# A change to a kernel

A Trainium2 kernel in raw Bass. Each change is traced through the code before it is run; then its result is given, and at the end why.

## The inputs

From the reference program:

~~~python
kernel_name = 'mk_seq_postln_d4_jaxref_r8_6b11e8'
~~~

The reference program's inputs, by name, type and shape:

~~~text
L0_attn_x: float32 [4, 512, 128]
L0_attn_time_decay: float32 [128, 1]
L0_attn_time_first: float32 [128, 1]
L0_attn_time_mix: float32 [1, 1, 128]
L0_attn_Wk: float32 [128, 128]
L0_attn_Wv: float32 [128, 128]
L0_attn_Wr: float32 [128, 128]
L0_attn_Wo: float32 [128, 128]
L0_ffn_W: float32 [8, 128, 128]
L0_ffn_b: float32 [8, 128]
L0_ffn_logits: float32 [8]
L0_ffn_u: float32 [8]
L1_attn_Wq: float32 [8, 8]
L1_attn_Wk: float32 [8, 8]
L1_attn_Wv: float32 [8, 8]
L1_attn_W_out: float32 [128, 128]
L1_attn_b_out: float32 [128]
L1_ffn_gate_w: float32 [8, 128]
L1_ffn_gate_b: float32 [8]
L1_ffn_w1: float32 [8, 128, 176]
L1_ffn_b1: float32 [8, 176]
L1_ffn_w3: float32 [8, 128, 176]
L1_ffn_b3: float32 [8, 176]
L1_ffn_w2: float32 [8, 176, 128]
L1_ffn_b2: float32 [8, 128]
L1_ffn_sw1: float32 [128, 176]
L1_ffn_sb1: float32 [176]
L1_ffn_sw3: float32 [128, 176]
L1_ffn_sb3: float32 [176]
L1_ffn_sw2: float32 [176, 128]
L1_ffn_sb2: float32 [128]
L2_attn_wq: float32 [128, 128]
L2_attn_wk: float32 [128, 128]
L2_attn_wv: float32 [128, 128]
L2_attn_wo: float32 [128, 128]
L2_ffn_ln1_w: float32 [128]
L2_ffn_ln2_w: float32 [128]
L2_ffn_wqkv: float32 [192, 128]
L2_ffn_wo: float32 [128, 128]
L2_ffn_gate_w: float32 [8, 128]
L2_ffn_w13: float32 [8, 512, 128]
L2_ffn_w2: float32 [8, 128, 256]
L3_attn_Wq: float32 [128, 128]
L3_attn_bq: float32 [128]
L3_attn_Wk: float32 [128, 32]
L3_attn_bk: float32 [32]
L3_attn_Wv: float32 [128, 32]
L3_attn_bv: float32 [32]
L3_attn_Wo: float32 [128, 128]
L3_attn_bo: float32 [128]
L3_attn_slopes: float32 [16]
L3_ffn_ln1_g: float32 [128]
L3_ffn_ln1_b: float32 [128]
L3_ffn_w1: float32 [512, 128]
L3_ffn_b1: float32 [512]
L3_ffn_ln2_g: float32 [512]
L3_ffn_ln2_b: float32 [512]
L3_ffn_w2: float32 [128, 512]
L3_ffn_b2: float32 [128]
~~~

## The kernel

This version passes the check below. Parts that the changes do not touch are left out, as marked.

~~~python
from contextlib import ExitStack
import numpy as np
import concourse.bass as bass
from concourse import mybir
F32 = mybir.dt.float32
BF16 = mybir.dt.bfloat16
ALU = mybir.AluOpType
ACT = mybir.ActivationFunctionType
AX_X = mybir.AxisListType.X
AX_XY = mybir.AxisListType.XY
P = 128
NB = 4
T = 512
NT = T // P
H = 16
HD = P // H
GH = 4
NG = H // GH
# ... lines 19 to 35 left out
NORM_BASE = [sum(NB * len(NORMS[q]) for q in range(p)) for p in range(9)]
LAYERS = [
    dict(phase=L1_ATTN, kv=H, scale=P ** -0.5, causal=False, rope=None, alibi=False),
    dict(phase=L2_ATTN, kv=H, scale=HD ** -0.5, causal=True, rope=0, alibi=False),
    dict(phase=L2_GQA, kv=NG, scale=HD ** -0.5, causal=True, rope=1, alibi=False),
    dict(phase=L3_ATTN, kv=NG, scale=1.0, causal=True, rope=None, alibi=True),
]
PREP_USES = [5 if c["rope"] is not None else 3 for c in LAYERS]
PREP_BASE = [sum(NB * n for n in PREP_USES[:i]) for i in range(4)]
CHAINS = [(0,), (1, 2), (3,)]
# ... lines 46 to 50 left out
ITEM_BASE = [sum(NB * NG * n for n in NI[:i]) for i in range(4)]
# ... lines 52 to 59 left out
def neighbours(L, b, g):
    chain = next(c for c in CHAINS if L in c)
    at = chain.index(L)
    before = chain[at - 1] if at else None
    after = chain[at + 1] if at + 1 < len(chain) else None
    is_first, is_last = isinstance(b, int) and b == 0, isinstance(b, int) and b == NB - 1
    last_block = None if is_first and before is None else (before, NB - 1) if is_first else (L, b - 1)
    next_block = None if is_last and after is None else (after, 0) if is_last else (L, b + 1)
    prev = (L, b, g - 1) if g else last_block and (*last_block, NG - 1)
    follow = (L, b, g + 1) if g < NG - 1 else next_block and (*next_block, 0)
    ahead = (L, b, g + 2) if g < 2 else next_block and (*next_block, g - 2)
    return prev, follow, ahead, next_block if g == 0 else None, last_block
# ... lines 72 to 78 left out
PE_PREP = {True: {0: 0, 2: 1, 4: 2, 6: 3, 8: 4}, False: {0: 0, 2: 1, 4: 2}}
DVE_PREP = {True: {0: 0, 2: 1, 4: 2, 6: 3}, False: {5: 2}}
ACT_PREP = {True: {0: ["xts"], 4: ["q0"], 6: ["q1"], 8: ["v", "k0"], 9: ["k1"]},
# ... lines 82 to 93 stand in the diff
BEFORE = {L1_MOE: 0, L2_MOE: 2}
MOE_CHUNKS = {L1_MOE: 13, L2_MOE: 16}
MOE_BASE = {L1_MOE: 0, L2_MOE: NB * 13}
# ... lines 97 to 129 left out
def is_first(b):
    return isinstance(b, int) and b == 0
def is_last(b):
    return isinstance(b, int) and b == NB - 1
def back(p, c, m):
# ... lines 135 to 141 stand in the diff
    eng.wait_ge(sem, count)
def build(nc, d):
    ctx = ExitStack()
    with ctx:
        def sb(name, shape, dt=F32):
            return ctx.enter_context(nc.sbuf_tensor(name, shape, dt))
        def sem(name):
            return ctx.enter_context(nc.semaphore(name))
# ... lines 150 to 178 left out
        QS = sb("QS", [P, H, T], BF16)
        KS = sb("KS", [P, H, T], BF16)
# ... lines 181 to 189 left out
        VA = sb("VA", [P, NT, H, VW])
        PT = [sb(f"PT{i}", [P, GH, T]) for i in range(2)]
        M = [sb(f"M{i}", [P, NT * GH]) for i in range(2)]
        MR = sb("MR", [P, NT * GH])
        MS = [sb(f"MS{i}", [P, NT, PARTS, GH], BF16) for i in range(2)]
        MSB = [sb(f"MSB{i}", [PARTS * GH, T], BF16) for i in range(2)]
# ... lines 196 to 201 stand in the diff
        slope_p = sb("slope_p", [H, PARTS], BF16)
        slope_w = sb("slope_w", [H, PARTS, T], BF16)
        YB = sb("YB", [P, NT, P])
# ... lines 205 to 240 left out
        qt0 = S1[0]
        LD_1 = 16 * (4 + 3 * H + 4)
        ld_c, ld_w0 = sem("load_first"), sem("load_l0_weights")
# ... lines 244 to 250 stand in the diff
            "act_z", "dve_z", "dve_sel", "pool_xm0", "dve_xm", "pe_kvr", "dve_km", "act_ke", "dve_rwkv"))
        c0a, c0b, sg_ready = sem("act_cols0"), sem("dve_cols0"), sem("act_sigmoid")
        kv_ready, wkv_ready, gated = sem("dve_kv"), sem("dve_wkv"), sem("pool_gated")
        (proj_ready, prep_evac, parts_ready, parts_stored, v_placed, s_ready, max_done, m_split, mt_ready, m_evac,
         st_ready, exp_done, pv_done, o_evac, ot_ready, o_normed, ao_ready, ao_evac, xts_ready, alibi_rows) = (sem(n) for n in (
# ... lines 256 to 261 stand in the diff
        stack_landed = [sem(f"dma_stack{g}") for g in range(NG)]
        shift_landed = [sem(f"dma_shift{i}") for i in range(2)]
        (lg_ready, gm_ready, ge_ready, gw_ready, gt_ready, gt_evac, rwb_ready, ab_ready, a_evac, u_ready, s1_ready,
         h_ready, yc_done) = (sem(n) for n in (
             "pe_logits", "dve_gmax", "act_gexp", "dve_gates", "pe_gates_t", "act_gates_t", "pool_rwb", "pe_ab", "act_a", "dve_u",
             "act_silu", "dve_h", "pe_chunk"))
        gates_placed, summed = sem("pool_gates"), sem("dve_summed")
        (qs_ready, qm_ready, fu_ready, fb_ready, fg_ready, fv_ready, fr_ready, fn_ready, ft_ready, ft_evac) = (sem(n) for n in (
# ... lines 270 to 275 stand in the diff
            return CC[0:rows, C_COLS[name][0] + i:C_COLS[name][0] + i + 1]
        def rc(name):
            return RC[:, R_COLS[name][0]:R_COLS[name][1]]
        def blk(t, b):
            return t[:, b * T:(b + 1) * T] if isinstance(b, int) else t[:, bass.ds(b * T, T)]
# ... lines 281 to 293 left out
        def U(L, b, g):
            return (b + NB * L) * NG + g
        def half(L, b, g):
            return (b + NB * L) * 2 + g // 2
        def item(L, b, g, i=0):
            return (b * NG + g) * NI[L] + (ITEM_BASE[L] + i)
        def sequence(L, unit, Fori):
            for g in range(NG):
                unit(L, 0, g)
            with Fori(1, NB - 1) as b:
                for g in range(NG):
                    unit(L, b, g)
            for g in range(NG):
                unit(L, NB - 1, g)
        def xt_bank(p, b):
            here = p in (L1_ATTN, L2_ATTN, L2_GQA, L3_ATTN) and not (is_last(b) and p != L2_ATTN)
            return bank[6] if here else bank[7]
        def prep_bank(L, b, what):
            if isinstance(b, int) and b == 0 and starts_chain(L):
# ... lines 313 to 318 left out
        def starts_chain(L):
            return any(L == c[0] for c in CHAINS)
        def ends_chain(L):
            return any(L == c[-1] for c in CHAINS)
# ... lines 323 to 328 left out
        def kv_slot(L, g, j):
            return g if LAYERS[L]["kv"] == NG else g * GH + j
        @block.sync
        def _(sp):
# ... lines 333 to 347 left out
            for i, n in enumerate(("l1_wq", "l1_wk", "l1_wv")):
                for h in range(H):
                    sp.dma_start(WQKV1[h * HD:(h + 1) * HD, i, h * HD:(h + 1) * HD], d[n]).then_inc(ld_1, 16)
# ... lines 351 to 355 left out
            sp.dma_start(MW3[:, 0:13 * P], d["m1_w3"]).then_inc(ld_m1, 16)
            sp.dma_start(MW2[:, 0:13, :], d["m1_w2"]).then_inc(ld_m1, 16)
            sp.dma_start(MB2[:, :], d["m1_b2"]).then_inc(ld_m1, 16)
# ... lines 359 to 364 stand in the diff
                for g in range(NG):
                    at_least(sp, stack_landed[g], B * 32)
                at_least(sp, parts_ready, B * 2 + 1)
                for j in range(PARTS):
                    sp.dma_start(bass.AP(tensor=scr_q, offset=j * T, ap=[[9 * T, P], [3 * T, 3], [1, T]]),
                                 PQ[:, :, :]).then_inc(parts_stored, 16)
                at_least(sp, parts_ready, B * 2 + 2)
# ... lines 372 to 379 stand in the diff
                    else:
                        sp.wait_ge(st_ready, item(L, b - 1, g, NI[L]))
                sp.dma_start(QS[0:STACK, g * GH:(g + 1) * GH, :],
                             bass.AP(tensor=scr_q, offset=g * GH * STACK * T, ap=[[T, STACK], [STACK * T, GH], [1, T]])
                             ).then_inc(stack_landed[g], 16)
                n = GH if LAYERS[L]["kv"] == H else 1
                sp.dma_start(KS[0:STACK, g * n:(g + 1) * n, :],
                             bass.AP(tensor=scr_k, offset=g * n * STACK * T, ap=[[T, STACK], [STACK * T, n], [1, T]])
                             ).then_inc(stack_landed[g], 16)
            def load_shift(L, b, g):
                at_least(sp, m_evac, U(L, b, g) + 1)
# ... lines 391 to 396 stand in the diff
                    sp.wait_ge(st_ready, ITEM_BASE[L])
                    for i in range(PARTS):
# ... lines 399 to 401 left out
                    sp.dma_start(KS[STACK:STACK + ALIBI, 0:NG, :], d["kpos"]).then_inc(alibi_rows, 16)
                if starts_chain(L):
                    store_parts(L, 0)
                    for g in range(3):
                        load_stack(L, 0, g)
                    load_shift(L, 0, 0)
                def unit(L, b, g):
# ... lines 409 to 421 stand in the diff
            sp.wait_ge(xt_evac, 4 * (L1_MOE + 1))
            sp.dma_start(MW1[:, :], d["m2_w1"]).then_inc(ld_m2, 16)
# ... lines 424 to 427 left out
            with sp.Fori(0, NB) as b:
                sp.wait_ge(normed, b + 4 * LAST + 1)
                sp.dma_start(d["out"][bass.ds(b, 1)].rearrange("a (t p) c -> p (a t) c", p=P), N1[:, :, :]).then_inc(out_done, 16)
            sp.wait_ge(out_done, 16 * NB)
        @block.gpsimd
        def _(pool):
            g = nc.gpsimd
            def wait(sem, count):
                at_least(pool, sem, count)
                if not isinstance(count, int):
                    pool.sem_inc(pool_passed, 1)
# ... lines 439 to 444 left out
            def shifted(b):
                at_least(pool, xm_ready, b)
                if not isinstance(b, int):
                    pool.sem_inc(pool_passed, 1)
                xs = XTP[:, b, 0:T] if isinstance(b, int) else XTP[:, bass.ds(b, 1), 0:T].rearrange("p a b -> p (a b)")
                g.tensor_tensor(XM0, xs, cols0[:, 0:1].to_broadcast([P, T]), ALU.mult).then_inc(xm0_ready, 1)
# ... lines 451 to 456 left out
            g.memset(VA[:, :, :, HD:HD + 1], 1.0)
            g.memset(RWT[:, :], 0.0).then_inc(pool_const, 1)
            pool.drain()
            def rstd(idx, eps):
                wait(var_ready, idx + 1)
                g.tensor_scalar(VE[:, :], MS2[:, :], eps, 1.0, ALU.add, ALU.mult)
                pool.drain()
                g.tensor_tensor(RSTD[:, :], VE[:, :], neg_half[:, :], ALU.pow).then_inc(rstd_ready, 1)
            def post_root(p, b):
                n0 = norm_index(p, b)
                if p == L2_GQA:
                    wait(var_ready, n0 + 1)
                    g.tensor_copy(blk(X1, b), YB[:, :, :].rearrange("p a b -> p (a b)")).then_inc(x_saved, 1)
                rstd(n0, LN_EPS)
            def post_save(p, b):
# ... lines 472 to 475 left out
                wait(normed, pi + 1) if len(NORMS[p]) == 1 else wait(var_ready, n0 + 2)
                if p in NEXT_BIAS:
                    if p == L0_MIX:
                        wait(sel_ready, 1)
# ... lines 480 to 489 left out
            def layer0_pool(b):
                if not is_last(b):
                    if is_first(b):
                        pool.wait_ge(ld_x, 48)
                    shifted(b + 1)
                if not is_first(b):
                    post(L0_MIX, b - 1)
                wait(wkv_ready, b + 1)
                wait(sg_ready, b + 1)
                g.tensor_tensor(KV, KV, SG, ALU.mult).then_inc(gated, 1)
                if not is_first(b):
                    if is_last(b):
                        prep_pool(0, 0)
                    post(L0_LINEAR, b - 1)
            def prep_pool(L, b):
                B = b + NB * L
                c = LAYERS[L]
                rope = c["rope"] is not None
                base = b * PREP_USES[L] + PREP_BASE[L]
                nk = c["kv"] * HD
                for i, (f, parts, n) in enumerate(((QF, PQ, P), (KF, PK, nk))):
                    x = "qk"[i]
                    if rope:
                        wait(prep_evac, base + 2 * i + 2)
                        g.tensor_tensor(f[0:n, :], RA[0:n, i, :], RB[0:n, i, :], ALU.add).then_inc(rotated, 1)
                        pool.drain()
                    else:
                        wait(prep_evac, base + i + 1)
                    wait(cast_done, B * 4 + 1 + CASTS[rope].index(x + "0" if rope else x))
                    g.tensor_tensor(RA[0:n, i, :], f[0:n, :], parts[0:n, 0, :], ALU.subtract).then_inc(rest_ready, 1)
                    wait(cast_done, B * 4 + 1 + CASTS[rope].index(x + "1"))
                    pool.drain()
                    g.tensor_tensor(parts[0:n, 2, :], RA[0:n, i, :], parts[0:n, 1, :], ALU.subtract).then_inc(parts_ready, 1)
            def place_v(L, b, gg):
                c = LAYERS[L]
                n = GH if c["kv"] == H else 1
                wait(prep_evac, (b + 1) * PREP_USES[L] + PREP_BASE[L])
                wait(pv_done, (U(L, b, gg) - 3) * NT)
                g.tensor_copy(VA[:, :, gg * n:(gg + 1) * n, 0:HD],
                              VST[:, :, gg * n * HD:(gg + 1) * n * HD].rearrange("p t (h e) -> p t h e", e=HD)
                              ).then_inc(v_placed, 1)
            def shift(L, b, gg):
                m = M[gg % 2][:, :].rearrange("p (t j) -> p t j", j=GH)
                r = MR[:, :].rearrange("p (t j) -> p t j", j=GH)
                to = MS[gg % 2]
                wait(max_done, item(L, b, gg, NI[L]))
                wait(mt_ready, U(L, b, gg) - 1)
# ... lines 537 to 542 left out
                g.tensor_tensor(to[:, :, 2, :], r, to[:, :, 1, :], ALU.subtract).then_inc(m_split, 1)
            def start_pool(L):
                if L:
# ... lines 546 to 551 stand in the diff
                    shift(L, 0, 0)
                    shift(L, 0, 1)
                def unit(L, b, gg):
                    prev, follow, ahead, prep, end = neighbours(L, b, gg)
                    if gg == 0:
                        place_v(L, b, 3)
# ... lines 558 to 565 stand in the diff
                        place_v(ahead[0], ahead[1], 1)
                    if gg == 3 and ahead:
                        place_v(ahead[0], ahead[1], 2)
                    if ahead:
                        shift(*ahead)
                sequence(L, unit, pool.Fori)
            def moe_pool(p):
                def body(b):
                    if p == L1_MOE:
                        wait(gt_evac, b * 2 + 2)
                        wait(y_ready, b + NB * p)
                        g.tensor_copy(RWB[:, :], blk(RW9, b)).then_inc(rwb_ready, 1)
                    else:
                        pool.wait_ge(gw_ready, gate_part(p, int(is_last(b))) + 1)
                        if not is_first(b):
                            wait(summed, b * E)
                        here = GW[:, b * NT:(b + 1) * NT, 0:E] if isinstance(b, int) else GW[:, bass.ds(b * NT, NT), 0:E]
                        g.tensor_copy(gates_here[:, :, :], here).then_inc(gates_placed, 1)
                    if is_first(b):
                        post(LAYERS[BEFORE[p]]["phase"], NB - 1)
# ... lines 586 to 600 left out
            def ffn_root(b):
                wait(fv_ready, b + 1)
                g.tensor_scalar(FVE[:, :], FMS[:, :], LN_EPS, 1.0, ALU.add, ALU.mult)
# ... lines 604 to 615 left out
        def _(act):
            a = nc.scalar
            def xt_out(p, b):
# ... lines 619 to 623 left out
                elif p == L2_GQA:
# ... lines 625 to 635 left out
            def layer0_act(b):
# ... lines 637 to 640 left out
                if is_first(b):
# ... lines 642 to 648 left out
                else:
                    xt_out(L0_MIX, b - 1)
                    if is_last(b):
# ... lines 652 to 654 left out
            def prep_act(L, b, what):
                c = LAYERS[L]
                B = b + NB * L
                base = b * PREP_USES[L] + PREP_BASE[L]
                nk = c["kv"] * HD
# ... lines 660 to 662 left out
                if what == "xts" and isinstance(b, int):
                    return
                if what == "xts":
                    act.wait_ge(xt_evac, post_index(c["phase"] - 1, b) + 1)
                    at_least(act, proj_ready, base)
                    a.activation(XTS[:, :], blk(XT, b), ACT.Copy).then_inc(xts_ready, 1)
                elif what == "v":
                    if c["alibi"]:
                        return
                    act.wait_ge(proj_ready, base + PREP_USES[L])
                    at_least(act, v_placed, B * NG)
                    a.activation(VST[:, :, 0:nk], tiles(prep_bank(L, b, "v")[:, :])[:, :, 0:nk], ACT.Copy).then_inc(prep_evac, 1)
                elif what in ("q", "k"):
                    act.wait_ge(proj_ready, base + i + 1)
                    at_least(act, parts_ready, B * 2 - 1 + i)
                    at_least(act, parts_stored, B * 96)
                    if c["alibi"]:
                        k = dict(func=ACT.Identity, scale=HD ** -0.5 if i == 0 else 1.0, bias=bqs[:, :] if i == 0 else cc("bk", rows=n))
                    else:
                        k = dict(func=ACT.Copy)
                    a.activation(parts[0:n, 0, :], prep_bank(L, b, what)[0:n, :], **k).then_inc(cast_done, 1)
                    a.activation(f[0:n, :], prep_bank(L, b, what)[0:n, :], **k).then_inc(prep_evac, 1)
                elif what[1] == "0":
                    act.wait_ge(rotated, b * 2 + (NB * 2 * (L - 1) + i + 1))
                    at_least(act, parts_stored, B * 96)
                    a.activation(parts[0:n, 0, :], f[0:n, :], ACT.Copy).then_inc(cast_done, 1)
                else:
                    act.wait_ge(rest_ready, B * 2 + i + 1)
                    a.activation(parts[0:n, 1, :], RA[0:n, i, :], ACT.Copy).then_inc(cast_done, 1)
            def m_out(L, b, g):
                w = U(L, b, g)
# ... lines 694 to 705 stand in the diff
                c = LAYERS[L]
                p = c["phase"]
                places = ACT_PREP
                if starts_chain(L):
                    m_out(L, 0, 0)
                def unit(L, b, g):
                    u = U(L, b, g)
                    prev, follow, ahead, prep, end = neighbours(L, b, g)
                    for i, (kt, js) in enumerate(ST_ITEMS[L]):
# ... lines 715 to 719 left out
                                     tiles(bank[st_bank(L, g, i)][:, 0:w * len(js)], len(js)), ACT.Exp,
                                     scale=c["scale"]).then_inc(exp_done, 1)
                        if prep:
# ... lines 723 to 740 stand in the diff
                a.activation(GE[:, t, :], GL[:, t, :], ACT.Exp).then_inc(ge_ready, 1)
            def moe_act(p):
                L = BEFORE[p]
                n = MOE_CHUNKS[p]
                def body(b):
                    k0 = b * n + MOE_BASE[p]
                    for c in range(n):
# ... lines 748 to 756 left out
                        if is_first(b):
                            if c == 0:
                                ao_out(L, NB - 1)
                            if c == XT_OUT_AT:
                                xt_out(LAYERS[L]["phase"], NB - 1)
                            if c == LATE_GATES_AT:
                                gate_exp(p, 1)
                        elif c == XT_OUT_AT:
                            xt_out(p, b - 1)
                        if is_last(b):
# ... lines 767 to 779 left out
            def ffn_out(b):
                for c in range(4):
                    act.wait_ge(ft_ready, b * 4 + c + 1)
                    if c == 0:
                        at_least(act, y_ready, b + NB * LAST)
                    a.activation(HT2[:, c, :], bank[4 + c % 2][:, :], ACT.Identity, scale=cc("f_ln2_g", c), bias=cc("f_ln2_b", c)).then_inc(ft_evac, 1)
            for b in range(NB + 1):
                if b == 0:
                    ao_out(3, NB - 1)
# ... lines 789 to 797 left out
        def _(dve):
# ... lines 799 to 806 left out
            def norm(kind, src, dst, idx, first):
# ... lines 808 to 822 left out
            def post_sum(p, b):
                pi = post_index(p, b)
                dve.wait_ge(y_ready, pi + 1)
# ... lines 826 to 853 left out
            def mixed(b):
                xb = XTP[:, b, 1:T + 1] if isinstance(b, int) else XTP[:, bass.ds(b, 1), 1:T + 1].rearrange("p a b -> p (a b)")
                dve.wait_ge(xm0_ready, b + 1)
                v.scalar_tensor_tensor(XM, xb, cc("mix"), XM0, ALU.mult, ALU.add).then_inc(xm_ready, 1)
            dve.wait_ge(ld_c, 32)
            v.tensor_scalar(cols0[:, 0:1], cc("mix"), -1.0, 1.0, ALU.mult, ALU.add).then_inc(c0b, 1)
            dve.drain().then_inc(o_normed, 1)
# ... lines 861 to 891 left out
            def layer0_dve(b):
# ... lines 893 to 900 left out
                v.tensor_tensor(KV, KE, bank[1][:, :], ALU.mult).then_inc(kv_ready, 1)
                dve.drain()
                for i, src in enumerate((KV, KE)):
                    v.tensor_tensor_scan(SA[:, i, 1:T + 1], cols0[:, 2:3].to_broadcast([P, T]), src, 0.0, ALU.mult, ALU.add)
                if is_first(b):
                    dve.wait_ge(ld_x, 48)
                if not is_last(b):
                    mixed(b + 1)
                if not is_first(b):
# ... lines 910 to 912 left out
                v.scalar_tensor_tensor(KV, KV, cols0[:, 3:4], SA[:, 0, 0:T], ALU.mult, ALU.add).then_inc(wkv_ready, 1)
                v.scalar_tensor_tensor(KE, KE, cols0[:, 3:4], SA[:, 1, 0:T], ALU.mult, ALU.add)
# ... lines 915 to 917 left out
                v.reciprocal(KE, KE)
                if not is_first(b):
# ... lines 920 to 923 left out
                v.tensor_tensor(RWKV, KV, KE, ALU.mult).then_inc(rwkv_ready, 1)
                if is_first(b):
# ... lines 926 to 932 left out
            def prep_dve(L, b, i):
                c = LAYERS[L]
                B = b + NB * L
                base = b * PREP_USES[L] + PREP_BASE[L]
                what = prep_uses(L)[i]
                nk = c["kv"] * HD
                if what == "v":
                    if c["alibi"]:
                        dve.wait_ge(proj_ready, base + i + 1)
                        at_least(dve, v_placed, B * NG)
                        v.tensor_tensor(VST[:, :, 0:nk], tiles(prep_bank(L, b, "v")[:, :])[:, :, 0:nk],
                                        rc("bv").rearrange("p (a b) -> p a b", a=1).to_broadcast([P, NT, nk]), ALU.add).then_inc(prep_evac, 1)
                elif c["rope"] is not None:
# ... lines 946 to 948 left out
                    at_least(dve, parts_ready, B * 2 - 1 + k)
                    v.tensor_tensor((RB if sw else RA)[0:n, k, :], prep_bank(L, b, what)[0:n, :], tables[0:n, c["rope"], int(sw), :],
                                    ALU.mult).then_inc(prep_evac, 1)
            def reduce(L, b, g, i):
# ... lines 953 to 955 left out
                if i == 0:
                    at_least(dve, m_split, U(L, b, g) - 1)
                if masked_by_reduce(L, t):
                    at = t * GH + js[0]
                    if not isinstance(b, int):
                        dve.sem_inc(dve_passed, 1)
                    v.tensor_tensor_reduce(masked_scores[S_ORDER[L][i]][:, 0:kl], bank[S_ORDER[L][i]][:, 0:kl], maskw[:, T - kl:T], -1.0, FLT_MAX,
                                           ALU.add, ALU.min, M[g % 2][:, at:at + 1]).then_inc(max_done, 1)
# ... lines 964 to 971 stand in the diff
                dve.drain()
                v.tensor_tensor(AO[:, :, g * 32:(g + 1) * 32].rearrange("p t (j e) -> p t j e", j=GH), o[:, :, :, 0:HD],
                                r.to_broadcast([P, NT, GH, HD]), ALU.mult).then_inc(o_normed, 1)
            def attention_dve(L):
                c = LAYERS[L]
                p = c["phase"]
# ... lines 978 to 990 left out
                def unit(L, b, g):
                    u = U(L, b, g)
                    prev, follow, ahead, prep, end = neighbours(L, b, g)
                    for i in range(NI[L]):
                        if ahead and i < NI[ahead[0]]:
                            reduce(*ahead, i)
                        if prep:
# ... lines 998 to 1005 stand in the diff
                            post_stats(LAYERS[end[0]]["phase"], end[1])
                        if end and (g, i) == end_at(L, b)["norm"]:
                            post_norm(LAYERS[end[0]]["phase"], end[1])
                        if end and (g, i) == end_at(L, b)["stats2"]:
                            post_stats2(LAYERS[end[0]]["phase"], end[1])
                        if end and (g, i) == end_at(L, b)["norm2"]:
                            post_norm2(LAYERS[end[0]]["phase"], end[1])
                        if L == 3 and is_last(b) and (g, i) == TERNARY_ABS_AT:
                            ternary_sums()
                        if L == 3 and is_last(b) and (g, i) == TERNARY_AT:
                            ternary()
# ... lines 1017 to 1023 stand in the diff
                                gates_out(GATED_BY[L], GATES_T_AT[i], bank[1], True)
                sequence(L, unit, dve.Fori)
                if ends_chain(L):
                    o_norm(L, NB - 1, NG - 1, U(L, NB - 1, NG - 1))
            def top(src, onehot, tmp, mx):
# ... lines 1029 to 1034 left out
                v.tensor_tensor(tmp, tmp, rev[:, :].rearrange("p (a b) -> p a b", a=1).to_broadcast([P, n, E]), ALU.mult)
# ... lines 1036 to 1040 left out
            def gates(p, part, steps=range(3)):
# ... lines 1042 to 1052 left out
                if 1 in steps:
# ... lines 1054 to 1056 left out
                    v.reciprocal(mx, mx)
                    dve.drain()
                    v.tensor_tensor(ge, ge, bc(mx), ALU.mult)
# ... lines 1060 to 1066 left out
                if 2 in steps:
                    v.scalar_tensor_tensor(gb, go, MASKED, gb, ALU.mult, ALU.add)
# ... lines 1069 to 1075 left out
                    v.tensor_tensor(w, ge, go, ALU.mult)
                    dve.drain()
                    if p == L2_MOE:
                        v.tensor_reduce(mx, w, AX_X, ALU.add)
                        dve.drain()
                        v.reciprocal(mx, mx)
                        dve.drain()
                        v.tensor_tensor(w, w, bc(mx), ALU.mult).then_inc(gw_ready, 1)
# ... lines 1084 to 1110 left out
            def moe_dve(p):
                n = MOE_CHUNKS[p]
                before = LAYERS[BEFORE[p]]["phase"]
                def body(b):
                    k0 = b * n + MOE_BASE[p]
                    first = isinstance(b, int) and b == 0
                    for c in range(n):
                        dve.wait_ge(a_evac, k0 + c + 1)
                        if p == L1_MOE:
                            at_least(dve, s1_ready, b * n + c + 1 - back(p, c, 2))
                            v.scalar_tensor_tensor(U1[c % 2], bank[2 + c % 2][:, :], cc("m_b3", c), A1[c % 2], ALU.add, ALU.mult).then_inc(u_ready, 1)
                            dve.wait_ge(s1_ready, b * n + c + 1)
                        at_least(dve, yc_done, k0 + c + 1 - back(p, c, NH1[p]))
                        if p == L1_MOE:
                            v.tensor_tensor(H1[c % NH1[p]], bank[4 + c % 2][:, :], S1[c % 2], ALU.mult).then_inc(h_ready, 1)
                        else:
                            v.tensor_tensor(H1[c % NH1[p]], bank[2 + c % 2][:, :], A1[c % 2], ALU.mult).then_inc(h_ready, 1)
# ... lines 1128 to 1131 left out
                        end = (before, NB - 1) if first else (p, b - 1)
# ... lines 1133 to 1157 left out
            def ternary():
                w2 = FW2[:, :, :].rearrange("p a b -> p (a b)")
                dve.wait_ge(qm_ready, 1)
                v.tensor_scalar(qa[:, 0, 2:4], bank[5][:, 0:2], 1.0 / (T * P), 1e-5, ALU.mult, ALU.max).then_inc(qm_used, 1)
# ... lines 1162 to 1179 left out
            def slopes():
# ... lines 1181 to 1190 left out
                v.tensor_copy(slope_w[:, :, :], slope_p[:, :].rearrange("p (a b) -> p a b", b=1).to_broadcast([H, PARTS, T])).then_inc(slope_ready, 1)
# ... lines 1192 to 1240 left out
        def _(pe):
            mm = nc.tensor.matmul
            tr = nc.tensor.transpose
            def xt(p, b, to):
# ... lines 1245 to 1253 left out
            def y_out(lhs, w, b, p):
                for i in range(NT):
                    r = mm(Y[:, i * P:(i + 1) * P], lhs[:, i * P:(i + 1) * P], w, start=True, stop=True)
                r.then_inc(y_ready, 1)
# ... lines 1258 to 1287 left out
            def prep_pe(L, b, i):
                c = LAYERS[L]
                B = b + NB * L
# ... lines 1291 to 1294 left out
                if i == 0:
                    if prep_bank(L, b, what) is bank[7]:
                        pe.wait_ge(xt_evac, NB * c["phase"] - 2)
                    elif prep_bank(L, b, what) is bank[6]:
                        pe.wait_ge(xt_evac, b + NB * c["phase"] - 2)
# ... lines 1300 to 1303 left out
                if what == "v":
                    x = blk(XT, b) if isinstance(b, int) else XTS[:, :]
                    if not isinstance(b, int):
# ... lines 1307 to 1309 left out
                else:
                    if not isinstance(b, int) and n < P:
                        pe.sem_inc(pe_passed, 1)
# ... lines 1313 to 1344 left out
            def values(L, b, g, kt):
                u = U(L, b, g)
                q0 = q_from(L, kt)
                if kt == 0:
                    at_least(pe, o_evac, u)
# ... lines 1350 to 1352 left out
                    r = mm(bank[4][32 * j:32 * (j + 1), q0:T], VA[:, kt, kv_slot(L, g, j), :], PT[kt % 2][:, j, q0:T],
                           start=(kt == 0), stop=(kt == NT - 1))
                r.then_inc(pv_done, 1)
# ... lines 1356 to 1376 stand in the diff
                r.then_inc(ao_ready, 1)
            def attention_pe(L):
                c = LAYERS[L]
                p = c["phase"]
                if starts_chain(L):
# ... lines 1382 to 1385 left out
                    pe.wait_ge(prep_evac, PREP_BASE[L] + PREP_USES[L])
                    for g in range(2):
                        for i in range(NI[L]):
# ... lines 1389 to 1394 left out
                            if g == 0 and i == XT_BESIDE:
                                xt(L0_MIX if L == 0 else p - 1, NB - 1, bank[7])
                            if g == 0 and L == 0 and i == LINEAR_BESIDE:
                                linear_y(NB - 1)
                            if g == 0 and L == 0 and i == LINEAR_XT_BESIDE:
                                xt(L0_LINEAR, NB - 1, bank[7])
                def unit(L, b, g):
                    u = U(L, b, g)
                    prev, follow, ahead, prep, end = neighbours(L, b, g)
                    for i in range(NI[L]):
                        score_t(L, b, g, i)
                        if ahead:
                            score(*ahead, i)
                        if prep:
                            at = PE_PREP[LAYERS[prep[0]]["rope"] is not None]
                            if i in at:
                                prep_pe(*prep, at[i])
                        if prev and i == 1:
                            values(*prev, NT - 1)
                        for kt in range(NT - 1):
                            if i == min(kt_end(L, kt) + 1, NI[L] - 1):
# ... lines 1416 to 1427 stand in the diff
                        if L == 3 and is_last(b) and (g, i) == TERNARY_SUM_AT:
                            pe.wait_ge(qs_ready, 1)
                            pe.wait_ge(max_done, ITEM_BASE[L] + NB * NG * NI[L])
                            mm(bank[5][:, 0:2], ones[:, :], qa[:, 0, 0:2], start=True, stop=True).then_inc(qm_ready, 1)
                        if L in GATED_BY and is_last(b):
                            if g == 2 and i in LOGITS_AT:
                                logits(GATED_BY[L], LOGITS_AT[i], bank[5])
                            if GATED_BY[L] == L1_MOE and g == 3 and i in GATES_T_AT:
                                gates_t(GATED_BY[L], GATES_T_AT[i], bank[0])
                                gates_t(GATED_BY[L], GATES_T_AT[i], bank[1], True)
# ... lines 1438 to 1448 stand in the diff
                pe.wait_ge(max_done, ITEM_BASE[L] + NB * NG * NI[L])
            def logits(p, b, to):
                pe.wait_ge(xt_evac, NB * (p - 1) + b + 1)
                first = 0 if b < GATED_FIRST else b
                if b == 0:
                    pe.wait_ge(max_done, ITEM_BASE[BEFORE[p]] + NB * NG * NI[BEFORE[p]])
# ... lines 1455 to 1459 left out
            def gates_t(p, b, to, parts=False):
# ... lines 1461 to 1463 left out
                elif parts:
# ... lines 1465 to 1472 left out
            def moe_pe(p):
# ... lines 1474 to 1482 left out
                def up(b, c):
# ... lines 1484 to 1489 left out
                    if p == L1_MOE:
                        if c == 0 and is_last(b):
# ... lines 1492 to 1494 left out
                def down(b, c):
# ... lines 1496 to 1507 left out
                    if c == n - 1 and p == L1_MOE:
# ... lines 1509 to 1511 left out
                        r.then_inc(y_ready, 1)
                    elif c == n - 1:
                        pe.drain().then_inc(y_ready, 1)
                def body(b):
                    first = isinstance(b, int) and b == 0
                    for c in range(n):
# ... lines 1518 to 1540 left out
                        elif c == XT_AT:
                            if is_last(b):
                                pe.wait_ge(prep_evac, PREP_BASE[AFTER[p]] + PREP_USES[AFTER[p]])
# ... lines 1544 to 1567 left out
            def ffn_down(b):
# ... lines 1569 to 1574 left out
                r.then_inc(y_ready, 1)
# ... lines 1576 to 1686 left out
~~~

## The check

Each version is built for the chip and then run in the instruction-level simulator with its race detector on. The run must end, and the outputs must be finite and agree with the reference within bounds. A version can fail by a data race, a semaphore race, a deadlock, NaN or inf, wrong values, a read of memory that it has not written, or a refusal by the build. The simulator fills memory that was never written with NaN and refuses most reads of bytes that still belong to an earlier tile.

## Change 1, to the kernel above

~~~diff
--- before.py
+++ after.py
@@ -82,12 +82,12 @@
             False: {0: ["xts"], 1: ["q"], 3: ["k"], 4: ["q1"], 5: ["v"], 6: ["k1"]}}
 CASTS = {True: ["q0", "q1", "k0", "k1"], False: ["q", "k", "q1", "k1"]}
 SHIFT_T_AT, O_OUT_AT, O_T_AT, O_NORM_AT, AO_T_AT, AO_OUT_AT = 3, 3, 6, 7, 9, 10
-Y_AT, Y_SUM_AT, Y_STATS_AT = (1, 1), (1, 4), (1, 6)
-LATER = dict(norm=(2, 2), stats2=(2, 5), norm2=(3, 3), xt=(3, 6), out=(3, 7))
-EARLIER = dict(norm=(2, 1), stats2=(2, 1), norm2=(2, 3), xt=(2, 6), out=(2, 7))
+RECIP_AT, Y_AT, Y_SUM_AT, Y_STATS_AT = (1, 0), (2, 0), (2, 1), (2, 1)
+LATER = dict(norm=(2, 6), stats2=(2, 8), norm2=(3, 4), xt=(3, 6), out=(3, 7))
+EARLIER = dict(norm=(2, 5), stats2=(2, 5), norm2=(2, 5), xt=(2, 8), out=(2, 9))
 GATED_FIRST = NB - 1
-LOGITS_AT, GATES_AT = {2: 0, 4: 1, 9: 2}, 9
-GATES_T_AT = {5: 0, 7: 1, 9: 2}
+LOGITS_AT, GATES_AT = {2: 0, 4: 1, 10: 2}, (3, 0)
+GATES_T_AT = {9: 0, 11: 1, 13: 2}
 TERNARY_ABS_AT, TERNARY_SUM_AT, TERNARY_AT, SLOPES_AT = (2, 0), (2, 1), (2, 8), (3, 12)
 LATE_LOGITS_AT, LATE_GATES_AT, LATE_T_AT = 6, 7, 11
 GATED_BY = {0: L1_MOE, 2: L2_MOE}
@@ -135,7 +135,15 @@
     n = MOE_CHUNKS[p]
     return m if c >= m else c + n - max(j for j in range(n) if j % m == c)
 def end_at(L, b):
-    return EARLIER if is_last(b) and any(L == c[-1] for c in CHAINS) else LATER
+    return EARLIER if is_last(b) and L in GATED_BY else LATER
+def relaid(L, b):
+    return not (is_last(b) and any(L == c[-1] for c in CHAINS))
+def ends_before(L):
+    return sum(c[-1] < L for c in CHAINS)
+def relaid_block(L, b):
+    return b + NB * L - ends_before(L)
+def turned_unit(L, g):
+    return ends_before(L) * NG + g
 def at_least(eng, sem, count):
     if isinstance(count, int) and count <= 0:
         return
@@ -196,6 +204,10 @@
         OT = sb("OT", [P, T])
         OR = sb("OR", [P, NT * GH])
         AO = sb("AO", [P, NT, P])
+        OU = sb("OU", [P, T])
+        sums = sb("sums", [P, H * T // P])
+        recips = sb("recips", [P, H * T // P])
+        recips_wide = sb("recips_wide", [P, T])
         AOT = sb("AOT", [P, T])
         slope = sb("slope", [H, 1])
         slope_r = sb("slope_r", [H, 1])
@@ -244,7 +256,7 @@
         ld_x, ld_0, ld_w, ld_1, ld_m1, ld_m2, ld_f = (sem("load_" + n) for n in
                                                       ("x", "l0", "weights", "l1", "moe1", "moe2", "ffn"))
         pool_const = sem("pool_const")
-        pool_passed, pe_passed, dve_passed = sem("pool_passed"), sem("pe_passed"), sem("dve_passed")
+        pool_passed, pe_passed, dve_passed, sp_passed = sem("pool_passed"), sem("pe_passed"), sem("dve_passed"), sem("sp_passed")
         y_ready, y_added, var_ready, rstd_ready, normed, x_saved, xt_ready, xt_evac, out_done = (sem(n) for n in (
             "pe_y", "dve_y_added", "dve_var", "pool_rstd", "dve_normed", "pool_x_saved", "pe_xt", "act_xt", "dma_out"))
         z_sem, z2_sem, sel_ready, xm0_ready, xm_ready, kvr_ready, km_ready, ke_ready, rwkv_ready = (sem(n) for n in (
@@ -256,6 +268,8 @@
              "pe_proj", "prep_evac", "pool_parts", "dma_parts", "pool_v", "pe_scores", "dve_max", "dve_shift",
              "pe_shift", "act_shift", "pe_scores_t", "act_exp", "pe_pv", "act_o", "pe_o_t", "dve_o", "pe_ao", "act_ao",
              "pool_xts", "dma_alibi"))
+        o_stored, o_landed, recip_done, recip_stored, recip_landed, o_scaled = (sem(n) for n in (
+            "dma_o_stored", "dma_o_landed", "dve_recip", "dma_recip_stored", "dma_recip_landed", "pool_o"))
         qm_used, tern_ready = sem("dve_absum_used"), sem("dve_ternary")
         slope_ready = sem("dve_slope")
         rotated, rest_ready, cast_done = sem("pool_rotated"), sem("pool_rest"), sem("act_cast")
@@ -270,6 +284,8 @@
             "dve_absum", "pe_absum", "pe_up", "dve_up", "act_gelu", "dve_fvar", "pool_frstd", "dve_fnorm", "pe_ft", "act_ft"))
         scr_q = nc.dram_tensor("scr_q", [H * STACK * T], BF16, kind="Internal").ap().tensor
         scr_k = nc.dram_tensor("scr_k", [H * STACK * T], BF16, kind="Internal").ap().tensor
+        scr_o = nc.dram_tensor("scr_o", [NG * P * T], F32, kind="Internal").ap().tensor
+        scr_r = nc.dram_tensor("scr_r", [H * T], F32, kind="Internal").ap().tensor
         def wc(name):
             return WC[:, W_COLS[name][0]:W_COLS[name][1]]
         def cc(name, i=0, rows=P):
@@ -359,6 +375,9 @@
             sp.dma_start(FW1[:, :], d["f_w1"]).then_inc(ld_f, 16)
             sp.dma_start(FW2[:, :, :], d["f_w2"]).then_inc(ld_f, 16)
             sp.dma_start(slope[:, :], d["slopes"]).then_inc(ld_f, 16)
+            def passed(b):
+                if not isinstance(b, int):
+                    sp.sem_inc(sp_passed, 1)
             def store_parts(L, b):
                 B = b + NB * L
                 nk = LAYERS[L]["kv"] * HD
@@ -372,8 +391,10 @@
                 for i in range(PARTS):
                     sp.dma_start(bass.AP(tensor=scr_k, offset=3 * i * T, ap=[[9 * T, nk], [T, 3], [1, T]]),
                                  PK[0:nk, :, :]).then_inc(parts_stored, 16)
-                at_least(sp, parts_stored, (B + 1) * 96)
             def load_stack(L, b, g):
+                if g == 0:
+                    at_least(sp, parts_stored, (b + NB * L + 1) * 96)
+                    passed(b)
                 if not (L == 0 and isinstance(b, int) and b == 0):
                     if isinstance(b, int) and b == 0:
                         sp.wait_ge(st_ready, item(L - 1, NB - 1, g, NI[L - 1]))
@@ -391,6 +412,33 @@
                 for i in range(PARTS):
                     sp.dma_start(QS[ROWS_SHIFT + i:ROWS_SHIFT + i + 1, g * GH:(g + 1) * GH, :],
                                  MSB[g % 2][i * GH:(i + 1) * GH, :]).then_inc(shift_landed[g % 2], 16)
+            def store_o(L, b, g):
+                r = relaid_block(L, b)
+                sp.wait_ge(o_evac, U(L, b, g) + 1)
+                passed(b)
+                if g == 0:
+                    at_least(sp, o_landed, r * 32)
+                    passed(b)
+                sp.dma_start(bass.AP(tensor=scr_o, offset=g * P * T, ap=[[T, P], [1, T]]), OT[:, :]).then_inc(o_stored, 16)
+            def load_o(L, b):
+                r = relaid_block(L, b)
+                sp.wait_ge(o_stored, (r + 1) * NG * 16)
+                passed(b)
+                at_least(sp, o_scaled, r)
+                passed(b)
+                sp.dma_start(sums[:, :], bass.AP(tensor=scr_o, offset=HD * T, ap=[[32 * T, H], [T // HD, HD], [1, T // HD]])).then_inc(o_landed, 16)
+                sp.dma_start(OU[:, :], bass.AP(tensor=scr_o, offset=0, ap=[[32 * T, H], [T, HD], [1, T]])).then_inc(o_landed, 16)
+            def store_recip(L, b):
+                r = relaid_block(L, b)
+                sp.wait_ge(recip_done, r + 1)
+                passed(b)
+                at_least(sp, recip_landed, r * 16)
+                passed(b)
+                sp.dma_start(bass.AP(tensor=scr_r, offset=0, ap=[[T // HD, P], [1, T // HD]]), recips[:, :]).then_inc(recip_stored, 16)
+            def load_recip(L, b):
+                sp.wait_ge(recip_stored, (relaid_block(L, b) + 1) * 16)
+                passed(b)
+                sp.dma_start(recips_wide[:, :], bass.AP(tensor=scr_r, offset=0, ap=[[T, H], [0, HD], [1, T]])).then_inc(recip_landed, 16)
             def attention_sp(L):
                 if LAYERS[L]["alibi"]:
                     sp.wait_ge(slope_ready, 1)
@@ -409,13 +457,23 @@
                     prev, follow, ahead, prep, end = neighbours(L, b, g)
                     if g == 0:
                         load_stack(L, b, 3)
+                    elif g == 1 and end:
+                        store_recip(*end)
+                    elif g >= 2 and ahead:
+                        load_stack(ahead[0], ahead[1], g - 1)
+                    if prev and relaid(*prev[:2]):
+                        store_o(*prev)
                     if follow:
                         load_shift(*follow)
+                    if end and g == 0:
+                        load_o(*end)
                     if prep:
                         store_parts(*prep)
-                        load_stack(*prep, 0)
-                    elif g >= 2 and ahead:
-                        load_stack(ahead[0], ahead[1], g - 1)
+                    next_block = neighbours(L, b, 0)[3]
+                    if g == 1 and next_block:
+                        load_stack(*next_block, 0)
+                    if g == 1 and end:
+                        load_recip(*end)
                 sequence(L, unit, sp.Fori)
             attention_sp(0)
             attention_sp(1)
@@ -546,6 +604,12 @@
                     prep_pool(L, 0)
                 for gg in range(3):
                     place_v(L, 0, gg)
+            def scale_o(L, b):
+                r = relaid_block(L, b)
+                wait(o_landed, (r + 1) * 32)
+                wait(recip_landed, (r + 1) * 16)
+                wait(y_ready, b + NB * LAYERS[L]["phase"])
+                g.tensor_tensor(AOT[:, :], OU[:, :], recips_wide[:, :], ALU.mult).then_inc(o_scaled, 1)
             def attention_pool(L):
                 p = LAYERS[L]["phase"]
                 if starts_chain(L):
@@ -558,8 +622,10 @@
                     if prep:
                         prep_pool(*prep)
                     if gg == 1 and end:
+                        scale_o(*end)
+                    if gg == 2 and end:
                         post_root(LAYERS[end[0]]["phase"], end[1])
-                    if gg == 2 and end:
+                    if gg == 3 and end:
                         post_save(LAYERS[end[0]]["phase"], end[1])
                     if gg == 2 and ahead:
                         place_v(ahead[0], ahead[1], 0)
@@ -694,12 +760,15 @@
                 act.wait_ge(mt_ready, w + 1)
                 at_least(act, shift_landed[g % 2], half(L, b, g) * 48)
                 a.activation(MSB[g % 2][:, :], bank[7][0:PARTS * GH, 0:T // 2].bitcast(BF16), ACT.Copy).then_inc(m_evac, 1)
-            def o_out(L, u, g):
+            def o_out(L, b, u, g):
                 act.wait_ge(pv_done, (u + 1) * NT)
+                if relaid(L, b) or g == 0:
+                    at_least(act, o_stored, (u - ends_before(L) * NG) * 16)
+                else:
+                    act.wait_ge(ot_ready, turned_unit(L, g))
                 a.activation(OT[:, :], bank[4][:, :], ACT.Copy).then_inc(o_evac, 1)
             def ao_out(L, b):
-                B = b + NB * L
-                act.wait_ge(ao_ready, B + 1)
+                act.wait_ge(ao_ready, ends_before(L) + 1)
                 at_least(act, y_ready, b + NB * LAYERS[L]["phase"])
                 a.activation(AOT[:, :], bank[6][:, :], ACT.Copy).then_inc(ao_evac, 1)
             def attention_act(L):
@@ -723,18 +792,16 @@
                             for what in places[LAYERS[prep[0]]["rope"] is not None].get(i, ()):
                                 prep_act(*prep, what)
                         if prev and i == O_OUT_AT:
-                            o_out(L, u - 1, g - 1)
+                            o_out(prev[0], prev[1], u - 1, prev[2])
                         if follow and i == SHIFT_T_AT + 1:
                             m_out(*follow)
-                        if end and g == 0 and i == AO_OUT_AT:
-                            ao_out(*end)
                         if end and (g, i) == end_at(L, b)["out"]:
                             xt_out(LAYERS[end[0]]["phase"], end[1])
-                        if L in GATED_BY and is_last(b) and (g, i) == (2, GATES_AT):
+                        if L in GATED_BY and is_last(b) and (g, i) == GATES_AT:
                             gate_exp(GATED_BY[L], 0)
                 sequence(L, unit, act.Fori)
                 if ends_chain(L):
-                    o_out(L, U(L, NB - 1, NG - 1), NG - 1)
+                    o_out(L, NB - 1, U(L, NB - 1, NG - 1), NG - 1)
             def gate_exp(p, part):
                 act.wait_ge(gm_ready, gate_part(p, part) + 1)
                 t = gate_tiles(part)
@@ -964,8 +1031,13 @@
                     return
                 v.tensor_reduce(M[g % 2][:, t * GH + js[0]:t * GH + js[-1] + 1], tiles(bank[S_ORDER[L][i]][:, 0:kl * len(js)], len(js)),
                                 AX_X, ALU.max, negate=True).then_inc(max_done, 1)
+            def recip(L, b):
+                r = relaid_block(L, b)
+                dve.wait_ge(o_landed, (r + 1) * 32)
+                at_least(dve, recip_stored, r * 16)
+                v.reciprocal(recips[:, :], sums[:, :]).then_inc(recip_done, 1)
             def o_norm(L, b, g, u):
-                dve.wait_ge(ot_ready, u + 1)
+                dve.wait_ge(ot_ready, turned_unit(L, g) + 1)
                 o = bank[7][:, :].rearrange("p (t j e) -> p t j e", t=NT, j=GH)
                 r = OR[:, :].rearrange("p (t j e) -> p t j e", t=NT, j=GH)
                 v.reciprocal(r, o[:, :, :, HD:HD + 1])
@@ -998,8 +1070,10 @@
                             at = DVE_PREP[LAYERS[prep[0]]["rope"] is not None]
                             if i in at:
                                 prep_dve(*prep, at[i])
-                        if prev and i == O_NORM_AT:
+                        if prev and not relaid(*prev[:2]) and i == O_NORM_AT:
                             o_norm(*prev, u - 1)
+                        if end and (g, i) == RECIP_AT:
+                            recip(*end)
                         if end and (g, i) == Y_SUM_AT:
                             post_sum(LAYERS[end[0]]["phase"], end[1])
                         if end and (g, i) == Y_STATS_AT:
@@ -1017,7 +1091,7 @@
                         if L == 0 and is_last(b) and (g, i) == SLOPES_AT:
                             slopes()
                         if L in GATED_BY and is_last(b):
-                            if (g, i) == (2, GATES_AT):
+                            if (g, i) == GATES_AT:
                                 gates(GATED_BY[L], 0)
                             if GATED_BY[L] == L1_MOE and g == 3 and i in GATES_T_AT:
                                 gates_out(GATED_BY[L], GATES_T_AT[i], bank[0])
@@ -1356,21 +1430,25 @@
             def shift_t(L, b, g):
                 w = U(L, b, g)
                 pe.wait_ge(m_split, w + 1)
-                pe.wait_ge(o_normed, w - 1) if not isinstance(w, int) or w > 1 else None
+                at_least(pe, m_evac, w)
+                if g > 1 and not relaid(L, b):
+                    pe.wait_ge(o_normed, turned_unit(L, g - 2) + 2)
+                elif g == 0 and is_first(b) and starts_chain(L):
+                    pe.wait_ge(o_normed, turned_unit(L, 0) + 1)
                 to = bank[7][0:PARTS * GH, 0:T // 2].bitcast(BF16)
                 for t in range(NT):
                     r = tr(to[:, t * P:(t + 1) * P], MS[g % 2][:, t, :, :].rearrange("p a b -> p (a b)"), identb[:, :])
                 r.then_inc(mt_ready, 1)
-            def o_t(L, u, shifts, last=False):
+            def o_t(L, u, g, shifts, last=False):
                 pe.wait_ge(o_evac, u + 1)
                 pe.wait_ge(m_evac, shifts)
                 if last:
-                    pe.wait_ge(o_normed, u + 1)
+                    pe.wait_ge(o_normed, turned_unit(L, g) + 1)
                 for t in range(NT):
                     r = tr(bank[7][:, t * P:(t + 1) * P], OT[:, t * P:(t + 1) * P], ident[:, :])
                 r.then_inc(ot_ready, 1)
             def ao_t(L, b, preps):
-                pe.wait_ge(o_normed, U(L, b, NG - 1) + 2)
+                pe.wait_ge(o_normed, turned_unit(L, NG - 1) + 2)
                 at_least(pe, prep_evac, preps)
                 for t in range(NT):
                     r = tr(bank[6][:, t * P:(t + 1) * P], AO[:, t, :], ident[:, :])
@@ -1416,12 +1494,13 @@
                                 values(L, b, g, kt)
                         if follow and i == SHIFT_T_AT:
                             shift_t(*follow)
-                        if prev and i == O_T_AT:
-                            o_t(L, u - 1, u + 2 if follow else u + 1, not follow)
-                        if end and g == 0 and i == AO_T_AT:
-                            ao_t(*end, PREP_BASE[prep[0]] + (prep[1] + 1) * PREP_USES[prep[0]] if prep else PREP_BASE[L] + NB * PREP_USES[L])
+                        if prev and not relaid(*prev[:2]) and i == O_T_AT:
+                            o_t(L, u - 1, g - 1, u + 2 if follow else u + 1, not follow)
                         if end and (g, i) == Y_AT:
-                            pe.wait_ge(ao_evac, end[1] + NB * end[0] + 1)
+                            next_block = neighbours(L, b, 0)[3]
+                            pe.wait_ge(prep_evac, PREP_BASE[next_block[0]] + (next_block[1] + 1) * PREP_USES[next_block[0]] if next_block
+                                       else PREP_BASE[L] + NB * PREP_USES[L])
+                            pe.wait_ge(o_scaled, relaid_block(*end) + 1)
                             y_out(AOT, attn_weights(end[0])[5], end[1], LAYERS[end[0]]["phase"])
                         if end and (g, i) == end_at(L, b)["xt"]:
                             xt(LAYERS[end[0]]["phase"], end[1], bank[6])
@@ -1438,11 +1517,11 @@
                 sequence(L, unit, pe.Fori)
                 if ends_chain(L):
                     values(L, NB - 1, NG - 1, NT - 1)
-                    o_t(L, U(L, NB - 1, NG - 1), U(L, NB - 1, NG - 1) + 1, True)
+                    o_t(L, U(L, NB - 1, NG - 1), NG - 1, U(L, NB - 1, NG - 1) + 1, True)
             def last_ao(L):
                 ao_t(L, NB - 1, NB * PREP_USES[L] + PREP_BASE[L])
             def last_y(L):
-                pe.wait_ge(ao_evac, NB * L + NB)
+                pe.wait_ge(ao_evac, ends_before(L) + 1)
                 y_out(AOT, attn_weights(L)[5], NB - 1, LAYERS[L]["phase"])
             def scored(L):
                 pe.wait_ge(exp_done, ITEM_BASE[L] + NB * NG * NI[L])
~~~

### Trace

**Step 1. The diff in order.**
- Constants: `RECIP_AT, Y_AT, Y_SUM_AT, Y_STATS_AT` become (1,0), (2,0), (2,1), (2,1). `LATER`, `EARLIER`, `LOGITS_AT`, `GATES_AT` and `GATES_T_AT` move later.
- Helpers: `end_at` now tests `GATED_BY`; `relaid`, `ends_before`, `relaid_block` and `turned_unit` are new.
- Space: SBUF `OU`, `sums`, `recips`, `recips_wide`; DRAM `scr_o`, `scr_r`; seven new semaphores.
- SP: the `parts_stored` wait moves into `load_stack`; `store_o`, `load_o`, `store_recip`, `load_recip` are added; the order inside `unit` changes.
- Pool: `scale_o` writes `AOT`; `post_root` and `post_save` each move one unit later.
- ACT: `o_out` gains a wait on `o_stored` or `ot_ready`; `ao_out` leaves the units and its count changes.
- DVE: `recip` is added; `o_norm` runs only for units that are not relaid.
- PE: `shift_t` gets new `m_evac` and `o_normed` waits; `o_t` and `ao_t` use `turned_unit`; `y_out` waits on `o_scaled`.

**Step 2. Block numbering.** Does `relaid_block` run without gaps? `CHAINS` gives `ends_before` = 0, 1, 1, 2 for L = 0..3. L0 relays b = 0..2, so r = 0..2. L1 gives b+4-1 = 3..6, L2 gives 7..9, and L3 gives 10..12. Each value appears once, so every `(r + 1)` count is one past the preceding block.

**Step 3. Shapes of the new DMAs.** `sums` is [128, 64]. Its source `[[32 * T, H], [T // HD, HD], [1, T // HD]]` has 16 x 8 x 64 elements from row offset 8 of each 32-row strip, where `VA[..., HD]` is 1.0. `OU` takes 16 x 8 x 512. `recips` goes out at p*64 = h*512 + 64*s, and `recips_wide` reads row h eight times. A repeated source is allowed. All SBUF sides step partitions in dim 0 only.

**Step 4. Reuse of OT and scr_o.** Can ACT overwrite `OT` while it is being stored? `o_out` waits `o_stored >= (u - ends_before(L) * NG) * 16`. For u = 5 that is 80, the five stores of units 0..4. At L1's first unit, u = 16 gives 192 = 12 stores, which is what L0 issued. The DMA page of the Trainium skill says that only the full 16 means landed, and these counts are full. `store_o` at g = 0 waits `o_landed >= r * 32` before it rewrites `scr_o`. Both reuses are held.

**Step 5. Reuse of the other relay buffers.** `load_o` for block r waits `o_scaled >= r`, so Pool has finished with `OU`. It has then also passed `recip_landed`, which follows `recip_stored` and `recip_done`, so `sums` and `recips_wide` are free too. `recip` waits `recip_stored >= r * 16` before it writes `recips`, and `store_recip` waits `recip_landed >= r * 16` before it rewrites `scr_r`. No unordered pair shows here.

**Step 6. Progress in a relaid block.** Does SP block a producer that it needs? Take block b = 1 of L0.
- At g = 0, SP stores unit (0,0,3). Its `o_evac` comes from ACT at i = 3 of this unit, after PE's `values` at i = 1.
- `load_shift` for g = 1 needs `m_evac` from ACT at i = 4. `load_o` follows.
- At g = 1, `store_recip` needs DVE's `recip` at (1,0), which needs that `load_o`.
- `load_recip` comes after `load_shift` for g = 2, which needs PE and ACT to reach i = 4 of g = 1.
- Pool's `scale_o` at gg = 1 then lets PE run `Y_AT` at (2,0).
- Pool made the split for g = 2 back at gg = 0, so PE's `shift_t` at (1,3) does not wait on `scale_o`.

The printed lines close no cycle here.

**Step 7. shift_t before the last block.** For a relaid block, `at_least(pe, m_evac, w)` guards bank 7 against the previous shift, and no `o_t` writes bank 7. The `elif` for g = 0 at a chain's start waits `turned_unit(L, 0) + 1` = 1 for L0. `dve.drain().then_inc(o_normed, 1)` supplies that 1 at the beginning, so the wait is met.

**Step 8. shift_t in the last block of L0.** `relaid(0, 3)` is False, since b = 3 is last and 0 ends a chain. The question is whether `pe.wait_ge(o_normed, turned_unit(L, g - 2) + 2)` can be met when PE reaches it.

PE calls `shift_t(*follow)` in unit g' at `SHIFT_T_AT` = 3, so `shift_t(0, 3, 2)` is issued in unit g' = 1 at i = 3. The wait there is `turned_unit(0, 0) + 2` = 0*4 + 0 + 2 = 2.

What has `o_normed` reached? The drain gave 1. `o_norm` is called only under `prev and not relaid(*prev[:2])`. Blocks 0..2 are relaid, so they add nothing. In block 3's unit 0, `prev` is (0,2,3), also relaid, which adds nothing. In unit 1, `prev` is (0,3,0), the first one not relaid. Its `o_norm` at i = 7 would bring the count to 2.

That `o_norm` waits `ot_ready >= turned_unit(0, 0) + 1` = 1. The only source is PE's `o_t(L, u - 1, g - 1, ...)` at `O_T_AT` = 6 of the same unit 1. PE's stream is in order and stands at i = 3. So PE waits for DVE's count of 2, and DVE waits for a transpose that PE issues three items later.

**Step 9. Is the arithmetic of step 8 sound?** The old wait was `o_normed >= w - 1`. For (0,3,2), w = 14, so it asked for 13 = the drain plus units 0..11, that is through unit w-3. The new count asks for the drain plus the normalised unit g-2, one unit later.

The other new counts agree with a single starting increment. `ao_t` waits `turned_unit(L, NG - 1) + 2` = 5 = 1 + 4. The final `o_t` waits `turned_unit(L, g) + 1` = 4 = 1 + 3. Some lines of DVE are left out, but an extra early increment there would also have loosened the old `ao_t` guard, and none is printed. The circular wait stands.

**Step 10. Remaining places.** `NI` is unprinted, so whether i = 13 is reached cannot be confirmed; `SLOPES_AT` (3,12) for L0 does show at least 13 items there. `scale_o` waits `y_ready` before it rewrites `AOT`, after the preceding `y_out`. For L3's last block, `xt` at (3,6) puts bank 6's evacuation on ACT before the final `o_out`. The final `ao_t` follows that through `o_evac`, `ot_ready` and `o_normed`. The new SBUF is about 4.5 KiB per partition, against a total that cannot be formed.

**Step 11. Weighing.** The relay path is ordered in blocks 0..2 of L0, as traced. In block 3 the `o_normed >= 2` wait of `shift_t(0, 3, 2)` precedes, on the same engine, the `o_t` on which that increment depends. This holds on every schedule. The forecast is a hang in L0's last block, with PE stuck at unit 1, i = 3. A refusal for space or an earlier race remains possible but unsupported by the printed lines.

Verdict before the run: it deadlocks (chance of passing: 4 in 100).

### Result

The version deadlocked.

~~~text
DeadlockException: Deadlock detected!
simulate(): machine quiescent with 26 timeline(s) still parked — deadlock:
  core 0 I-11925: parked on SemWait { wait: SyncWait { sync_type: semaphore, id: 153, ant_name: Some("dve_o"), wait_mode: sem_ge_imm, wait_value: Some(2), wait_reg: None }, receive_overhead_ns: 29 }
  core 0 I-1549: parked on SemWait { wait: SyncWait { sync_type: semaphore, id: 162, ant_name: Some("dma_recip_landed"), wait_mode: sem_ge_imm, wait_value: Some(48), wait_reg: None }, receive_overhead_ns: 8 }
  core 0 I-343: parked on SemWait { wait: SyncWait { sync_type: semaphore, id: 147, ant_name: Some("act_shift"), wait_mode: sem_ge_imm, wait_value: Some(15), wait_reg: None }, receive_overhead_ns: 0 }
  core 0 I-3625: parked on SemWait { wait: SyncWait { sync_type: semaphore, id: 148, ant_name: Some("pe_scores_t"), wait_mode: sem_ge_imm, wait_value: Some(213), wait_reg: None }, receive_overhead_ns: 4 }
[cut]
~~~

## Trying a fix

Step 8 found it: `dve_o` parked at 2 is `shift_t(0, 3, 2)`, waiting for `o_norm` of unit (0,3,0), whose transpose follows on PE. The repair must name unit g-3, the last transposed into bank 7: count `turned_unit(L, g - 2) + 1`. The message is cut.

~~~diff
--- before.py
+++ after.py
@@ -1433,5 +1433,5 @@
                 at_least(pe, m_evac, w)
                 if g > 1 and not relaid(L, b):
-                    pe.wait_ge(o_normed, turned_unit(L, g - 2) + 2)
+                    pe.wait_ge(o_normed, turned_unit(L, g - 2) + 1)
                 elif g == 0 and is_first(b) and starts_chain(L):
                     pe.wait_ge(o_normed, turned_unit(L, 0) + 1)
~~~

For L0's last block the shift of g = 2 now asks for 1, already supplied, and that of g = 3 asks for 2, supplied at (1,7), before PE's (2,3). Bank 7 stays guarded, since `o_t` of unit g-3 is the last one issued before the shift. The later chains add 4 per ended chain to both sides. The risk is a fault hidden behind this hang, in the rope layers or in left-out bank assignments. Chance of passing: 72 in 100.

The patched version passed the check.

The run confirms that the hang is gone and shows no second fault; the patched version was not run on a chip. The patch cures the fault, keeps the relay and gives up nothing.

"the repair must name unit g-3" is too strong: for g = 2 no such unit exists, and the wait is already met there. For g = 3 the wait can be met because the `o_t` that leads to the increment stands at (1,6) in PE's stream, before the shift at (2,3); the position (1,7) is DVE's, and the wait itself puts that increment before the shift's transposes. The printed lines show no other place to mend.

## Why change 1 failed

A shift may wait only for the normalisation of a unit whose `o_t` stands earlier in PE's stream. `SHIFT_T_AT` = 3 comes before `O_T_AT` = 6, so in unit g-1 that is unit g-3. Before the change, `o_normed >= w - 1` named this unit, w-3, and every unit raised the count.

By the code a chip would hang too: PE's wait precedes in its stream the transpose that it depends on.

The trace in hindsight. The forecast before the first run was right, and step 8 decided it.

Two phrases in step 8 are false. "`o_norm` is called only under" omits the call after `sequence` under `ends_chain(L)`. "The only source is PE's `o_t(L, u - 1, g - 1, ...)`" omits the `o_t` call after PE's `sequence`. Both omitted calls come after the units, so the cycle stands.

Step 8's DVE wait at `o_norm` is not in the visible message; DVE likely parks earlier, in `reduce`, for scores that PE has not issued.

Step 10 left `NI` open; the pass of the patched version shows that the late positions work. It also finds no fault in the relay path of steps 4 to 6.

To carry over. When a change renumbers a counted wait or alters which iterations raise its count, find the instructions that lead to the awaited increment. Any of them on the waiting engine must stand before the wait in that engine's stream; check this at each iteration that uses the wait, beginning with the first.
